# A change to a kernel

A Trainium2 kernel in raw Bass. Each change is traced through the code before it is run; then its result is given, and at the end why.

## The inputs

From the reference program:

~~~python
kernel_name = 'mk_decoder_preln_d1_seqx_r8_6490e1'
~~~

The reference program's inputs, by name, type and shape:

~~~text
x: float32 [16, 128, 256]
ctx_512: float32 [16, 128, 64]
L0_attn_Wr: float32 [256, 256]
L0_attn_br: float32 [256]
L0_attn_Wk: float32 [256, 256]
L0_attn_bk: float32 [256]
L0_attn_Wv: float32 [256, 256]
L0_attn_bv: float32 [256]
L0_attn_Wg: float32 [256, 256]
L0_attn_bg: float32 [256]
L0_attn_Wo: float32 [256, 256]
L0_attn_bo: float32 [256]
L0_attn_ln_g: float32 [256]
L0_attn_ln_b: float32 [256]
L0_attn_maa_k: float32 [256]
L0_attn_maa_v: float32 [256]
L0_attn_maa_r: float32 [256]
L0_attn_maa_g: float32 [256]
L0_attn_time_decay: float32 [32]
L0_attn_time_faaaa: float32 [32]
L0_xattn_Wq: float32 [256, 256]
L0_xattn_Wkv_expand: float32 [512, 64]
L0_xattn_Wout: float32 [256, 256]
L0_ffn_router_w: float32 [8, 256]
L0_ffn_w_gate: float32 [8, 256, 176]
L0_ffn_w_up: float32 [8, 256, 176]
L0_ffn_w_down: float32 [8, 176, 256]
L0_ffn_sw_gate: float32 [256, 704]
L0_ffn_sw_up: float32 [256, 704]
L0_ffn_sw_down: float32 [704, 256]
L0_ffn_shared_gate_w: float32 [256]
~~~

## The kernel

This version passes the check below. Parts that the changes do not touch are left out, as marked.

~~~python
from contextlib import ExitStack
import concourse.bass as bass
from concourse import mybir
F32 = mybir.dt.float32
F32R = mybir.dt.float32r
BF16 = mybir.dt.bfloat16
I32 = mybir.dt.int32
ALU = mybir.AluOpType
ACT = mybir.ActivationFunctionType
AX = mybir.AxisListType.X
P = 128
NEG = -1.0e30
def decoder_layer(nc, x, ctx_in, Wr, br, Wk, bk, Wv, bv, Wg, bg, Wo, bo, ln_g, ln_b,
                  maa_k, maa_v, maa_r, maa_g, time_decay, time_faaaa, Wq, Wkv, Wout,
                  router_w, w_gate, w_up, w_down, sw_gate, sw_up, sw_down, shared_gate_w, out):
    B, T, C = x.shape
    H = time_decay.shape[0]
# ... lines 18 to 21 left out
    E, _, I = w_gate.shape
    SI = sw_gate.shape[1]
    KC = C // P
    GB = 4
    NG = B // GB
    GT = GB * T
    HT = GT // 2
    NR = E * I
    NF = NR + SI
    FB = -(-NF // P)
    FP = FB * P
    FN = 2 * FB
# ... lines 34 to 38 left out
    with es:
# ... lines 40 to 45 left out
        def sem(name):
            return es.enter_context(nc.semaphore(name))
# ... lines 48 to 53 left out
        wGh = sb("wGh", [P, KC, FP], F32R)
        wUh = sb("wUh", [P, KC, FP], F32R)
        wGl, rawG = sb_with_view("wGl", "rawG", [P, KC, FP])
        wUl, rawU = sb_with_view("wUl", "rawU", [P, KC, FP])
        wDl, rawD = sb_with_view("wDl", "rawD", [P, FB, C])
        wDh, rawS = sb_with_view("wDh", "rawS", [P, FB, C])
# ... lines 60 to 74 left out
        xTf, pexB = sb_with_view("xTf", "pexB", [P, 2, KC, GT])
        hT = sb("hT", [P, 2, 2, HT], F32R)
        res = sb("res", [P, 2, GB, C], F32)
        hb = sb("hb", [P, 2, HT], F32)
        CWS = 3
        cwb = sb("cwb", [P, CWS, HT], F32)
        st = sb("st", [P, 2, GB, 6], F32)
        mv = sb("mv", [P, 2, GB, 2], F32)
        ve = sb("ve", [P, 2, GB], F32)
        rstd = sb("rstd", [P, 2, GB], F32)
        nm = sb("nm", [P, XH], F32)
        nm2 = sb("nm2", [P, 4, 2, XH], BF16)
        nmT = sb("nmT", [P, P], BF16)
# ... lines 88 to 94 stand in the diff
        XX = A[:, 2048:3072].rearrange("p (k b t) -> p k b t", k=KC, b=GB)
        vt = tokx
        gact = A[:, 3072:4096].rearrange("p (k n) -> p k n", k=KC)
        VW = 4 * N
        vpad = A[:, 4096:5120].rearrange("p (s n) -> p s n", s=2)
        rbd = A[:, 5120:6144].rearrange("p (s j t) -> p s j t", s=2, j=4)
        R2 = 6144
        xnT = A[:, R2:R2 + KC * GB * (T + 1)].rearrange("p (k b t) -> p k b t", k=KC, b=GB)
        xm = A[:, R2 + 1032:R2 + 3080].rearrange("p (s n) -> p s n", s=4)
        cwT = A[0:E + 1, R2 + 3080:R2 + 3080 + GT]
        att = A[:, R2:R2 + 4096].rearrange("p (s n) -> p s n", s=8)
# ... lines 106 to 131 left out
        tok2 = A[:, 5120:6144].rearrange("p (b c) -> p b c", b=GB)
        S = sb("S", [P, 400], F32)
# ... lines 134 to 153 left out
        cwD = nc.dram_tensor("cw_rows", (NG, E + 1, GT), F32, kind="Internal").ap()
        PSB = es.enter_context(nc.psum_tensor("bank", [P, 8, 512], F32))
        PS = [PSB[:, i, :] for i in range(8)]
# ... lines 157 to 244 left out
        xTf_hi = sem("xTf_hi")
# ... lines 246 to 249 left out
        r_step = sem("r_step")
        r_exp = sem("r_exp")
        cw_ready = sem("cw_ready")
        cw_turned = sem("cw_turned")
# ... lines 254 to 260 stand in the diff
        h_scaled = sem("h_scaled")
        h_hi = sem("h_hi")
        h_lo = sem("h_lo")
        down_done = sem("down_done")
        x3_ready = sem("x3_ready")
        out_done = sem("out_done")
        R_EXP = 14
        R_STEPS = 20
# ... lines 269 to 278 left out
        W_BANK = [0, 1, 5, 6, 7, 0, 1, 6, 7]
# ... lines 280 to 288 left out
        FW = [(wGh, wGl, rawG, 0, FP), (wGh, wGl, rawG, 1, FP), (wUh, wUl, rawU, 0, NU), (wUh, wUl, rawU, 1, NU)]
        FD = [(0, 6), (6, RB), (RB, RB + SB)]
        NFW = len(FW) + len(FD) + 1
        def split_part(n, pool_side):
            if n < 4:
                hi, lo, raw, k, width = FW[n]
# ... lines 295 to 303 left out
        def packed(n):
            return n % FB == FB - 1
        def hidden(n):
            return slice(0, P // 2) if packed(n) else slice(0, P)
        def up_part(bank, n):
            return bank[P // 2:P, 0:HT] if packed(n) else bank[:, HT:GT]
        def split_hi(n):
            if n < 4:
                hi, lo, raw, k, width = FW[n]
                return hi[:, k, 0:width], raw[:, k, 0:width]
            if n < 7:
                j0, j1 = FD[n - 4]
                return wDh[:, j0:j1, :], rawD[:, j0:j1, :]
            return wDh[0:64, FB - 1, :], rawD[0:64, FB - 1, :]
        def expert_rows(j):
            cuts = sorted({j * P, min((j + 1) * P, NF)} | {n * I for n in range(1, E + 1) if j * P < n * I < (j + 1) * P})
            return [(a - j * P, b - j * P, min(a // I, E)) for a, b in zip(cuts, cuts[1:])]
        def cw_bank(g):
            return 6 if g + 1 < NG else 1
        CW_DMAS = [len(expert_rows(n % FB)) for n in range(FN)]
# ... lines 324 to 338 stand in the diff
            for p, k in (("a", 2), ("b", 1), ("c", 2)):
                COUNT[f"x{b}{p}"] = k
        assert sum(COUNT.values()) == TICKS
        def ticks_at(g, point):
            first = sum(COUNT[p] for p in POINTS[:POINTS.index(point)])
            return range(first, first + COUNT[point])
        SPLIT_AT_END = dict(act=("y0",) + tuple(f"x{b}b" for b in range(GB)), pool=("n2", "y0") + tuple(f"x{b}b" for b in range(GB)))
        def split_late(engine, g, n):
            return 1 <= n <= FN and not any(n - 1 == ticks_at(g, p)[-1] for p in SPLIT_AT_END[engine])
        HIGH_AT = dict(n1=(3, 4), n2=(5, 6, 7))
        LOW_AT = dict(n5=(1, 2, 3), x0a=(0, 4, 5), r2=(6, 7))
        LOW_POOL_AT = dict(n5=(3,), x1c=(4,), x3c=(5, 6))
        @block.sync
        def _(sp):
            sp.dma_start(tokx, x[0:GB].rearrange("b t c -> t b c")).then_inc(x_in, 16)
            sp.dma_start(td, time_decay.partition_broadcast(P)).then_inc(decay_in, 16)
            sp.dma_start(bvB[:], bv.partition_broadcast(P)).then_inc(bias_in, 16)
            for n, v in ((MR, maa_r), (MK, maa_k), (MV, maa_v), (MG, maa_g), (BR, br), (BK, bk), (BG, bg)):
                with nc.allow_non_contiguous_dma(reason="256 values"):
                    sp.dma_start(cols[:, n, :], v.rearrange("(k p) -> p k", p=P)).then_inc(row_in, 16)
            sp.dma_start(tf, time_faaaa.partition_broadcast(P)).then_inc(row_in, 16)
            for d in range(2):
                sp.dma_start(kv_raw[:, :, d, :], Wkv.rearrange("(o p) l -> p o l", p=P)).then_inc(w_in[W_KV], 16)
            sp.wait_ge(rw_zero, 1)
            sp.dma_start(rw_raw[0:E, :], router_w).then_inc(w_in[W_RT], 16)
            sp.dma_start(rw_raw[E:E + 1, :], shared_gate_w.unsqueeze(0)).then_inc(w_in[W_RT], 16)
            for n, v in ((LNG, ln_g), (LNB, ln_b)):
                with nc.allow_non_contiguous_dma(reason="256 values"):
                    sp.dma_start(cols[:, n, :], v.rearrange("(k p) -> p k", p=P)).then_inc(edge_in, 16)
            sp.dma_start(boB[:], bo.partition_broadcast(P)).then_inc(edge_in, 16)
            for n in range(W_EARLY):
                sp.wait_ge(w_in[n], 16)
            for w, (raw, we, ws) in enumerate(((rawG, w_gate, sw_gate), (rawU, w_up, sw_up))):
                for k in range(KC):
                    ks = slice(k * P, (k + 1) * P)
                    sp.dma_start(raw[:, k, 0:NR].rearrange("p (e i) -> p e i", e=E), we[:, ks, :].rearrange("e p i -> p e i")).then_inc(f_in[2 * w + k], 16)
                    if w == 0:
                        sp.dma_start(raw[:, k, NR:NF], ws[ks, :]).then_inc(f_in[k], 16)
                        sp.dma_start(raw[:, k, NF:FP], sw_up[ks, NU - NR:SI]).then_inc(f_in[k], 16)
                    else:
                        sp.dma_start(raw[:, k, NR:NU], ws[ks, 0:NU - NR]).then_inc(f_in[2 + k], 16)
            for n, ((j0, j1), src) in enumerate(zip(FD, (wd, wd, sw_down))):
                s0 = (j0 - (RB if j0 >= RB else 0)) * P
                sp.dma_start(rawD[:, j0:j1, :], src[s0:s0 + (j1 - j0) * P, :].rearrange("(j p) c -> p j c", p=P)).then_inc(f_in[4 + n], 16)
            sp.dma_start(rawD[0:64, FB - 1, :], sw_down[SB * P:SI, :]).then_inc(f_in[7], 16)
            def ffn_tick(f, n):
                c = f * FN + n
                if n < FN:
                    if c >= CWS:
                        sp.wait_ge(h_scaled, c - CWS + 1)
                    for a, b, e in expert_rows(n % FB):
                        hs = slice((n // FB) * HT, (n // FB + 1) * HT)
                        sp.dma_start(cwb[a:b, c % CWS, :], cwD[f, e, hs].partition_broadcast(b - a)).then_inc(cwb_in[c % CWS], 16)
                for half, when in ((0, FB + 8), (1, TICKS - 1)):
                    if n == when:
                        sp.wait_ge(x3_ready, f * 2 + half + 1)
                        bs = slice(f * GB + 2 * half, f * GB + 2 * half + 2)
                        sp.dma_start(out[bs].rearrange("b t c -> t b c"), res[:, f % 2, 2 * half:2 * half + 2, :]).then_inc(out_done, 16)
            def point(g, name):
                if g:
                    for n in ticks_at(g, name):
                        ffn_tick(g - 1, n)
            for g in range(NG):
                sp.wait_ge(ctx_turned, g)
                sp.dma_start(cx[:], ctx_in[g * GB:(g + 1) * GB].rearrange("b t c -> t b c")).then_inc(ctx_arrived, 16)
                if g >= 2:
                    sp.wait_ge(out_done, 32 * (g - 1))
                sp.dma_start(res[:, g % 2], x[g * GB:(g + 1) * GB].rearrange("b t c -> t b c")).then_inc(xres_in, 16)
                for name in ("n0", "n1", "n2", "n3", "n4", "n5"):
                    point(g, name)
                if g + 1 < NG:
                    sp.wait_ge(vpad_ready, g * 8 + 8)
                    sp.wait_ge(y_part, g * 8 + 8)
                    sp.dma_start(tokx, x[(g + 1) * GB:(g + 2) * GB].rearrange("b t c -> t b c")).then_inc(x_in, 16)
                for b in range(GB):
                    for p in "abc":
                        point(g, f"x{b}{p}")
                point(g, "y0")
                for name in ("r0", "r1", "r2", "r3"):
                    point(g, name)
# ... lines 419 to 435 stand in the diff
            done = [0]
            def made(ins):
                done[0] += 1
                ins.then_inc(consts, 1)
# ... lines 440 to 477 left out
            def receptance(g, u):
# ... lines 479 to 487 left out
                pool.tensor_tensor(rbd[:, u % 2, :, :], rT[:, m, b * T:(b + 1) * T].unsqueeze(1).to_broadcast([P, 4, T]),
                                   mcol[:].unsqueeze(2).to_broadcast([P, 4, T]), ALU.mult).then_inc(rbd_ready, 1)
# ... lines 490 to 500 left out
            def decay_cut_half(n):
                hs = slice(n * H // 2, (n + 1) * H // 2)
# ... lines 503 to 505 left out
            def diagonal(n):
                hs = slice(H // 2 + n * H // 4, H // 2 + (n + 1) * H // 4)
# ... lines 508 to 514 left out
            def low_part(f, n):
                c = f * FN + n
                pool.wait_ge(h_hi, c + 1)
                hr = hidden(n)
                pool.tensor_tensor(hT[hr, c % 2, 1, :], hb[hr, c % 2, :], hT[hr, c % 2, 0, :].bitcast(F32),
                                   ALU.subtract).then_inc(h_lo, 1)
            def ffn_tick(f, n):
                if split_late("pool", f + 1, n):
                    low_part(f, n - 1)
                if n < FN:
                    c = f * FN + n
                    pool.wait_ge(gu_used, c + 1)
                    pool.wait_ge(cwb_in[c % CWS], cwb_landed(f, n))
                    hr = hidden(n)
                    pool.tensor_tensor(hb[hr, c % 2, :], hb[hr, c % 2, :], cwb[hr, c % CWS, :], ALU.mult).then_inc(h_scaled, 1)
            def split_low(n):
                pool.wait_ge(f_hi, n + 1)
                hi, lo, raw = split_part(n, True)
                pool.tensor_tensor(lo, raw, hi.bitcast(F32), ALU.subtract).then_inc(f_lo[1], 1)
            def point(g, name):
                if g:
                    for n in ticks_at(g, name):
                        ffn_tick(g - 1, n)
                    if name in SPLIT_AT_END["pool"]:
                        low_part(g - 1, n)
                else:
                    for n in LOW_POOL_AT.get(name, ()):
                        if name == "n5":
                            pool.wait_ge(xn_ready[1], GB)
                        split_low(n)
            for g in range(NG):
# ... lines 546 to 556 left out
                pool.tensor_tensor(res[:, g % 2], res[:, g % 2], boB[:].unsqueeze(1).to_broadcast([P, GB, C]), ALU.add).then_inc(xbo_ready, 1)
# ... lines 558 to 570 left out
                for b in range(GB):
                    point(g, f"x{b}a")
                    point(g, f"x{b}b")
                    for i in range(4):
                        pool.wait_ge(p_exp, g * 16 + 4 * b + i + 1)
                        e3 = weights_of(g, b)[:, i, :].rearrange("p (h t) -> p h t", h=4)
                        pool.affine_select(out=e3, in_=e3, compare_op=ALU.is_ge, fill=0.0, base=0,
                                           pattern=[[0, 4], [1, T]], channel_multiplier=-1).then_inc(p_ready, 1)
# ... lines 579 to 582 left out
                    point(g, f"x{b}c")
                point(g, "y0")
                layer_rstd(2, g)
                for name in ("r0", "r1", "r2", "r3"):
                    point(g, name)
# ... lines 588 to 608 stand in the diff
                act.dma_start(sq_raw[n], src.rearrange("(o p) i -> p o i", p=P)).then_inc(w_in[n], 16)
            act.wait_ge(decay_in, 16)
            act.activation(td, td, ACT.Exp).then_inc(td_exp, 1)
            def take_weight(n, dst):
                act.wait_ge(w_tp, n + 1)
                act.activation(dst, PS[W_BANK[n]][:, :].rearrange("p (i o) -> p i o", i=KC), ACT.Copy).then_inc(w_taken, 1)
# ... lines 615 to 617 left out
            def mixed_input(g):
                act.wait_ge(xn_turned[0], g * 4 + 4)
                act.wait_ge(edge_zero, g + 1)
                act.activation(xnT[:, 0, :, 1:T + 1], PS[2][:, :].rearrange("p (b t) -> p b t", b=GB), ACT.Copy).then_inc(xnT_act, 1)
# ... lines 622 to 630 left out
            def take_g(g):
                for m in range(2):
                    act.wait_ge(proj_done, g * 8 + 6 + m + 1)
                    act.activation(gact[:, m, :], PS[4 if m == 0 else 2][:, :], ACT.Silu, bias=cols[:, BG, m:m + 1]).then_inc(g_ready, 1)
            def pad_v(g, u):
                half, b = u // 4, u % 4
# ... lines 637 to 642 left out
                act.activation(vpad[:, u % 2, :].rearrange("p (h n) -> p h n", n=VW)[:, :, 0:N],
                               vt[:, b, half * P:(half + 1) * P].rearrange("p (h n) -> p h n", n=N), ACT.Copy).then_inc(vpad_ready, 1)
            def take_y(g, e):
# ... lines 646 to 648 left out
                act.activation(y_part_of(e), PS[4][:, 0:QT], ACT.Copy).then_inc(y_copied, 1)
                act.activation(y_sq, PS[4][:, 0:QT], ACT.Square).then_inc(y_squared, 1)
            def high_part(f, n):
                c = f * FN + n
                act.wait_ge(h_scaled, c + 1)
                if c >= 2:
                    act.wait_ge(down_done, c - 1)
                act.activation(hT[hidden(n), c % 2, 0, :], hb[hidden(n), c % 2, :], ACT.Copy).then_inc(h_hi, 1)
            def ffn_tick(f, n):
                if split_late("act", f + 1, n):
                    high_part(f, n - 1)
                if n < FN:
                    c = f * FN + n
                    act.wait_ge(gu_ready, c + 1)
# ... lines 663 to 673 stand in the diff
                    act.wait_ge(w_tp, 9)
                hi, raw = split_hi(n)
                act.activation(hi, raw, ACT.Copy).then_inc(f_hi, 1)
            def point(g, name):
                if g:
                    for n in ticks_at(g, name):
                        ffn_tick(g - 1, n)
                    if name in SPLIT_AT_END["act"]:
                        if name[0] == "x":
                            act.activation(spare, mhalf[:, 0:1], ACT.Exp).then_inc(exp_table, 1)
                        high_part(g - 1, n)
                else:
                    for n in HIGH_AT.get(name, ()):
                        split_high(n)
# ... lines 688 to 709 left out
            act.activation(wK[:], PS[W_BANK[W_KV]][:, :], ACT.Copy).then_inc(w_taken, 1)
            act.wait_ge(w_tp, W_RT + 1)
            act.activation(wR[:], PS[W_BANK[W_RT]][:, 0:KC * (E + 2)].rearrange("p (k e) -> p k e", k=KC), ACT.Copy).then_inc(w_taken, 1)
            take_g(0)
            for g in range(NG):
# ... lines 715 to 728 left out
                act.activation(cT, PS[0][:, 0:HT], ACT.Copy).then_inc(cT_ready, 1)
# ... lines 730 to 742 left out
                act.activation(xT1[:, 0, :], PS[1][:, :], ACT.Copy).then_inc(xT1_act, 1)
                point(g, "n5")
                for m in range(2):
                    act.wait_ge(qp_ready, g * 2 + m + 1)
                    act.activation(qT[:, m, :], PS[3 + m][:, :], ACT.Copy, scale=float(XD) ** -0.5).then_inc(q_ready, 1)
                if g == 0:
                    act.activation(spare, mhalf[:, 0:1], ACT.Exp).then_inc(exp_table, 1)
                def take_maxima(b):
                    act.wait_ge(nm_turned, g * 4 + b + 1)
                    act.activation(nmT[:], PS[score_base(g, b)].bitcast(BF16)[:, 0:P], ACT.Copy).then_inc(nmT_ready, 1)
# ... lines 753 to 760 left out
                def first_heads(b):
# ... lines 762 to 765 left out
                    act.activation(rec, src, ACT.Copy, scale=xcol[:, 1:2]).then_inc(o_copied, 1)
                    act.activation(yT[:, :, b * T:(b + 1) * T], src.rearrange("p (m t) -> p m t", m=KC), ACT.Copy, scale=xcol[:, 0:1]).then_inc(o_copied, 1)
# ... lines 768 to 783 left out
                        if b == GB - 1 and g + 1 < NG:
                            mixed_input(g + 1)
                        first_heads(b)
                if g == 0:
# ... lines 788 to 797 stand in the diff
                    take_rk(g + 1, 0)
                act.wait_ge(route_made, g + 1)
                act.activation(lgT, PS[0][:, 0:P], ACT.Copy).then_inc(route_copied, 1)
                if g + 1 < NG:
                    take_rk(g + 1, 1)
                act.wait_ge(r_step, g * R_STEPS + R_EXP)
                act.activation(r_e[:], r_z[:], ACT.Exp).then_inc(r_exp, 1)
# ... lines 805 to 823 stand in the diff
            def turn_weight(n):
                pe.wait_ge(w_in[n], 32 if n in (W_KV, W_RT) else 16)
                if n in W_SINCE:
                    pe.wait_ge(w_taken, taken_by_act(W_SINCE[n]))
                bank = PS[W_BANK[n]]
                if n == W_KV:
                    for o in range(4):
                        last = nc.tensor.transpose(bank[:, o * P:(o + 1) * P], kv_raw[:, o].rearrange("p d l -> p (d l)"), ident[:])
                elif n == W_RT:
# ... lines 833 to 841 left out
            def turn_norm(s, g, src, bank):
                for b in range(GB):
                    pe.wait_ge(xn_ready[s], g * 4 + b + 1)
                    for k in range(KC):
                        last = nc.tensor.transpose(PS[bank + k][:, b * T:(b + 1) * T], src[:, b, k * P:(k + 1) * P], ident[:])
                    last.then_inc(xn_turned[s], 1)
# ... lines 848 to 853 left out
            RING = [4, 2, 3]
            def project(g, i):
                for m in range(2):
                    n = 2 * i + m
                    bank = PS[RING[n % 3]]
# ... lines 859 to 866 left out
                    for k in range(KC):
# ... lines 868 to 874 left out
                        else:
                            last = mm(bank[:, :], wA[:, i, k, m * P:(m + 1) * P], xm[:, c % 4, :], start=k == 0, stop=k == 1)
                    last.then_inc(proj_done, 1)
            def three(out_ap, wh, wl, xh, xl, start, stop, skip=False):
                mm(out_ap, wh, xh, start=start, stop=False, skip_group_check=skip)
                mm(out_ap, wh, xl, start=False, stop=False, skip_group_check=skip)
                return mm(out_ap, wl, xh, start=False, stop=stop, skip_group_check=skip)
            def gate_up(f, n):
                c, hf, j = f * FN + n, n // FB, n % FB
                js, t = slice(j * P, (j + 1) * P), slice(hf * HT, (hf + 1) * HT)
                if n == 0:
# ... lines 886 to 898 stand in the diff
                        break
                    for k in range(KC):
                        last = three(bank[:, a:a + HT], wh[:, k, js], wl[:, k, js], xTf[:, 0, k, t], xTf[:, 1, k, t],
                                     k == 0, k == 1, True)
                last.then_inc(gu_ready, 1)
            def down(f, n):
                c, hf, j = f * FN + n, n // FB, n % FB
# ... lines 906 to 912 stand in the diff
                    t = slice(b * T, (b + 1) * T)
                    o = PS[7][:, b * C:(b + 1) * C]
                    mm(o, hi[:, t], wDh[hr, j, :], start=(j == 0 and b == 0), stop=False, skip_group_check=True)
# ... lines 916 to 921 stand in the diff
                if 2 <= n < FN + 2:
                    down(f, n - 2)
            def point(g, name):
                if g:
                    for n in ticks_at(g, name):
                        ffn_tick(g - 1, n)
# ... lines 928 to 943 left out
            for g in range(NG):
                def scores(u):
# ... lines 946 to 954 left out
                    for i in range(4):
# ... lines 956 to 958 left out
                        elif n == 4 and g >= 2:
                            pe.wait_ge(gu_used, (g - 1) * FN)
                        elif n == 5 and g:
                            pe.wait_ge(cwT_ready, g)
                        elif n == 6 and g >= 2:
                            pe.wait_ge(x3_ready, (g - 1) * 2)
                        rows = slice(32 * i, 32 * i + 32)
                        mm(PS[SCORE_BANKS[n % 7]][:, :], kT[rows, m, t], rbd[rows, u % 2, :, :], start=True, stop=True).then_inc(s_ready, 1)
# ... lines 967 to 978 left out
                def variance(e):
                    m, pair = e // 2, e % 2
# ... lines 981 to 1002 left out
                for m in range(2):
                    for e in range(2):
                        rows = slice(L * e, L * e + L)
                        mm(PS[1 + e][:, m * HT:(m + 1) * HT], wK[rows, m * P:(m + 1) * P], cT[rows, :], start=m == 0, stop=True,
                           skip_group_check=True).then_inc(kp_ready, 1)
# ... lines 1008 to 1023 left out
                for m in range(2):
                    for b in range(GB):
                        rows = slice(32 * b, 32 * b + 32)
                        last = mm(PS[spread + b][:, m * P:(m + 1) * P], headsel[rows, m, :], gn_y[rows, :], start=True, stop=True,
                                  skip_group_check=True)
# ... lines 1029 to 1062 left out
                def query_scores(b):
                    t = slice(b * T, (b + 1) * T)
                    for i in range(4):
# ... lines 1066 to 1073 left out
                        mm(PS[score_base(g, b) + i][:, :], identb[:], maskS[:].unsqueeze(1).to_broadcast([P, 4, P]), start=True, stop=False,
                           skip_group_check=True)
                        if b == 0 and i == 2:
                            pe.wait_ge(q_ready, g * 2 + 2)
                    for m in range(2):
                        for i in range(4):
                            rows = slice(32 * i, 32 * i + 32)
                            mm(PS[score_base(g, b) + i][:, m * 2 * P:(m + 1) * 2 * P], qT[rows, m, t], kbd[rows, m, :, t], start=False, stop=True,
                               skip_group_check=True).then_inc(x_scored, 1)
# ... lines 1083 to 1086 left out
                def key_scores(b):
# ... lines 1088 to 1094 left out
                    for h in range(4):
                        for i in range(4):
                            rows = slice(32 * i, 32 * i + 32)
                            last = mm(PS[score_base(g, b) + i][:, h * T:(h + 1) * T], kbd[rows, h // 2, h % 2, t], qT[rows, h // 2, t], start=False, stop=True,
                                      skip_group_check=True)
# ... lines 1100 to 1136 left out
                else:
                    for b in range(GB):
# ... lines 1139 to 1144 left out
                        if b == GB - 1 and g + 1 < NG:
                            pe.wait_ge(p_exp, g * 16 + 16)
                            turn_norm(0, g + 1, tokx, 2)
                        attend(b)
                if g == 0:
                    turn_norm(0, 1, tokx, 2)
                point(g, "y0")
# ... lines 1152 to 1168 stand in the diff
                for k in range(KC):
                    for z in range(2):
                        for b in range(GB):
                            last = mm(PS[0][32 * b:32 * b + E + 2, 0:P], wR[:, k, :], xTf[:, z, k, b * T:(b + 1) * T].bitcast(F32),
                                      start=k == 0 and z == 0, stop=k == 1 and z == 1, skip_group_check=True)
                last.then_inc(route_made, 1)
# ... lines 1175 to 1189 stand in the diff
                last.then_inc(cw_turned, 1)
# ... lines 1191 to 1202 stand in the diff
            def pair(bank):
                return bank[:, :].rearrange("p (b c) -> p b c", b=2)
            def half_stats(s, src, q):
                i = 0 if s == 0 else 1
                for b in (2 * q, 2 * q + 1):
                    nc.vector.bn_stats(st[:, i, b, :], src[:, b, :]).then_inc(ln_stats[s], 1)
            def half_means(s, g, q):
# ... lines 1210 to 1213 left out
                if q:
                    dve.wait_ge(ln_mean[s], g * 4 + GB)
                    ts(ve[:, i, :], mv[:, i, :, 1], LN_EPS, None, ALU.add).then_inc(ln_var[s], 1)
            def layer_stats(s, g, src):
# ... lines 1218 to 1224 left out
                ts(ve[:, i, :], mv[:, i, :, 1], LN_EPS, None, ALU.add).then_inc(ln_var[s], 1)
            def layer_apply(s, g, src, dst, batches=range(GB)):
                i = 0 if s == 0 else 1
                dve.wait_ge(ln_rstd[s], g + 1)
                for b in batches:
                    ts(dst[:, b, :], src[:, b, :], mv[:, i, b, 0:1], rstd[:, i, b:b + 1], ALU.subtract, ALU.mult).then_inc(xn_ready[s], 1)
            nc.vector.memset(rw_raw, 0.0).then_inc(rw_zero, 1)
            dve.wait_ge(consts, HEADVAR_MADE)
            nc.vector.tensor_reduce(mcol[:], headvar[:, 0, 0:P // N].rearrange("p (q j) -> p j q", j=4), AX, ALU.add).then_inc(head_step, 1)
            dve.wait_ge(head_step, 1)
            ts(mcol[:], mcol[:], float(N), None, ALU.mult).then_inc(mask_cols, 1)
            dve.wait_ge(mask_cols, 1)
            nc.vector.tensor_reduce(xcol[:], mcol[:].rearrange("p (w j) -> p w j", w=2), AX, ALU.add).then_inc(mask_cols, 1)
            dve.wait_ge(td_exp, 1)
            ts(td, td, 1.0e30, -1.0, ALU.min, ALU.mult).then_inc(td_neg, 1)
# ... lines 1240 to 1243 left out
            nc.vector.tensor_reduce(b_mean, bv_head, AX, ALU.add).then_inc(head_step, 1)
            dve.wait_ge(head_step, 2)
            ts(b_mean, b_mean, 1.0 / N, None, ALU.mult).then_inc(head_step, 1)
            layer_apply(0, 0, tokx, tokx)
            dve.wait_ge(head_step, 3)
            tt(bv_head, bv_head, b_mean.unsqueeze(2).to_broadcast([P, H, N]), ALU.subtract).then_inc(head_step, 1)
            def input_differences(g):
                dve.wait_ge(xn_turned[0], g * 4 + 4)
                dve.wait_ge(edge_zero, g + 1)
                nc.vector.tensor_copy(xnT[:, 1, :, 1:T + 1], PS[3][:, :].rearrange("p (b t) -> p b t", b=GB)).then_inc(xnT_dve, 1)
                dve.wait_ge(xnT_act, g + 1)
                tt(XX[:, 0], xnT[:, 0, :, 0:T], xnT[:, 0, :, 1:T + 1], ALU.subtract).then_inc(xx_ready, 1)
                dve.wait_ge(xnT_dve, g + 1)
                tt(XX[:, 1], xnT[:, 1, :, 0:T], xnT[:, 1, :, 1:T + 1], ALU.subtract).then_inc(xx_ready, 1)
            def mixed_input(g, c):
# ... lines 1259 to 1263 left out
                stt(xm[:, c % 4, :].rearrange("p (b t) -> p b t", b=GB), XX[:, k], cols[:, MR + i, k:k + 1],
                    xnT[:, k, :, 1:T + 1], ALU.mult, ALU.add).then_inc(xm_ready, 1)
# ... lines 1266 to 1296 left out
            def ffn_tick(f, n):
                if n - 2 in (FB - 1, FN - 1):
                    half = (n - 2) // FB
# ... lines 1300 to 1307 left out
            def point(g, name):
                if g:
                    for n in ticks_at(g, name):
                        ffn_tick(g - 1, n)
                else:
                    for n in LOW_AT.get(name, ()):
                        dve.wait_ge(f_hi, n + 1)
                        hi, lo, raw = split_part(n, False)
                        tt(lo, raw, hi.bitcast(F32), ALU.subtract).then_inc(f_lo[0], 1)
            for g in range(NG):
# ... lines 1318 to 1407 left out
                def attended(b):
# ... lines 1409 to 1413 left out
                    tt(yT[:, :, b * T:(b + 1) * T], PS[attend_bank(g, b)][:, 0:2 * P].rearrange("p (m t) -> p m t", m=KC),
                       rec.rearrange("p (m t) -> p m t", m=KC), ALU.mult).then_inc(yT_ready, 1)
                def second_heads(b):
                    src, y3 = PS[4][:, 2 * P:4 * P], yT[:, :, b * T:(b + 1) * T]
                    dve.wait_ge(o_copied, ((g - 1) * 4 + b) * 2 + 2)
                    stt(rec, src, xcol[:, 0:1], rec, ALU.mult, ALU.add).then_inc(sums_ready, 1)
                    stt(y3, src.rearrange("p (m t) -> p m t", m=KC), xcol[:, 1:2], y3, ALU.mult, ALU.add).then_inc(o_taken, 1)
                def normalised(b):
# ... lines 1422 to 1428 left out
                    tt(y3, y3, rec.rearrange("p (m t) -> p m t", m=KC), ALU.mult).then_inc(yT_ready, 1)
# ... lines 1430 to 1466 left out
                for q in range(2):
                    dve.wait_ge(wout_ready, g * 2 + q + 1)
                    tt(X[:, 2 * q:2 * q + 2, :], pair(PS[q]), X[:, 2 * q:2 * q + 2, :], ALU.add).then_inc(x2_ready, 1)
# ... lines 1470 to 1472 left out
                if g:
                    ffn_tick(g - 1, ticks_at(g, "r0")[0])
                if g + 1 < NG:
                    mixed_input(g + 1, 0)
                layer_apply(2, g, X, tok2)
                if g:
# ... lines 1479 to 1491 stand in the diff
                    for c in range(4, 8):
                        mixed_input(g + 1, c)
                steps = [0]
                def step(ins):
                    steps[0] += 1
                    ins.then_inc(r_step, 1)
                    dve.wait_ge(r_step, g * R_STEPS + steps[0])
# ... lines 1499 to 1513 left out
                step(ts(r_z[:, :, 1], lg[:, :, E], -1.0, None, ALU.mult))
                assert steps[0] == R_EXP
# ... lines 1516 to 1518 left out
                step(ts(r_d, r_e, 1.0, None, ALU.add))
                step(nc.vector.reciprocal(r_w, r_d))
                step(tt(r_z[:, :, 0], r_e[:, :, 0], r_w[:, :, 0], ALU.mult))
                step(tt(r_o1, r_o1, over(r_w[:, :, 0], E), ALU.mult))
                step(tt(r_o2, r_o2, over(r_z[:, :, 0], E), ALU.mult))
# ... lines 1524 to 1542 stand in the diff
          'L0_attn_maa_r', 'L0_attn_maa_g', 'L0_attn_time_decay', 'L0_attn_time_faaaa', 'L0_xattn_Wq', 'L0_xattn_Wkv_expand',
          'L0_xattn_Wout', 'L0_ffn_router_w', 'L0_ffn_w_gate', 'L0_ffn_w_up', 'L0_ffn_w_down', 'L0_ffn_sw_gate',
          'L0_ffn_sw_up', 'L0_ffn_sw_down', 'L0_ffn_shared_gate_w']
def kernel(**inputs):
    import numpy as np
# ... lines 1548 to 1560 left out
~~~

## The check

Each version is built for the chip and then run in the instruction-level simulator with its race detector on. The run must end, and the outputs must be finite and agree with the reference within bounds. A version can fail by a data race, a semaphore race, a deadlock, NaN or inf, wrong values, a read of memory that it has not written, or a refusal by the build. The simulator fills memory that was never written with NaN and refuses most reads of bytes that still belong to an earlier tile.

## Change 1, to the kernel above

~~~diff
--- before.py
+++ after.py
@@ -88,7 +88,7 @@
         cx = sb("cx", [P, GB, L], F32)
         at_A = -(-nc.sbuf_base // 32) * 32
         A = sb("A", [P, 10240], F32)
-        hT_last = nc.alloc_sbuf_tensor_at("hT_last", [P, 6, 2, HT], F32R, offset=at_A)
+        hT_last = nc.alloc_sbuf_tensor_at("hT_last", [P, 3, 2, GT], F32R, offset=at_A)
         rT = A[:, 0:1024].rearrange("p (m t) -> p m t", m=KC)
         kT = A[:, 1024:2048].rearrange("p (m t) -> p m t", m=KC)
         tokx = A[:, 2048:3072].rearrange("p (b c) -> p b c", b=GB)
@@ -254,7 +254,15 @@
         cwT_ready = sem("cwT_ready")
         cw_out = sem("cw_out")
         cwb_in = [sem(f"cwb_in{s}") for s in range(CWS)]
-        last_cwb_in = [sem(f"last_cwb_in{s}") for s in range(8)]
+        last_cwb_in = [sem(f"last_cwb_in{s}") for s in range(4)]
+        last_gate = sem("last_gate")
+        last_up = sem("last_up")
+        last_silu = sem("last_silu")
+        last_used = sem("last_used")
+        last_scaled = sem("last_scaled")
+        last_hi = sem("last_hi")
+        last_lo = sem("last_lo")
+        last_down = sem("last_down")
         gu_ready = sem("gu_ready")
         silu_done = sem("silu_done")
         gu_used = sem("gu_used")
@@ -324,15 +332,14 @@
         def cwb_landed(g, n):
             c = g * FN + n
             return 16 * sum(CW_DMAS[m % FN] for m in range(c % CWS, c + 1, CWS))
-        LAST_C = (NG - 1) * FN
-        AHEAD = 10
-        SILU_AHEAD = 8
-        LAST_BANKS = [5, 6, 2, 3, 4]
-        LAST_HB, LAST_HT, LAST_CW = 12, 6, 8
-        hb_last = A[:, R2:R2 + LAST_HB * HT].rearrange("p (s n) -> p s n", s=LAST_HB)
-        cwb_last = A[:, LAST_HT * 2 * HT:LAST_HT * 2 * HT + LAST_CW * HT].rearrange("p (s n) -> p s n", s=LAST_CW)
-        def last_cwb_landed(n):
-            return 16 * sum(CW_DMAS[m] for m in range(n % LAST_CW, n + 1, LAST_CW))
+        AHEAD = 5
+        LAST_PAIRS = [(5, 6), (2, 3), (4, 0)]
+        LAST_SUMS = (7, 1)
+        LAST_HB, LAST_HT, LAST_CW = 6, 3, 4
+        hb_last = A[:, R2:R2 + LAST_HB * GT].rearrange("p (s n) -> p s n", s=LAST_HB)
+        cwb_last = A[:, LAST_HT * 2 * GT:LAST_HT * 2 * GT + LAST_CW * GT].rearrange("p (s n) -> p s n", s=LAST_CW)
+        def last_cwb_landed(j):
+            return 16 * sum(CW_DMAS[m] for m in range(j % LAST_CW, j + 1, LAST_CW))
         POINTS = ["n0", "n1", "n2", "n3", "n4", "n5"] + [f"x{b}{p}" for b in range(GB) for p in "abc"] + ["y0", "r0", "r1", "r2", "r3"]
         COUNT = dict(n0=1, n1=2, n2=2, n3=2, n4=1, n5=1, y0=2, r0=2, r1=1, r2=1, r3=1)
         for b in range(GB):
@@ -419,17 +426,15 @@
                 sp.wait_ge(cwT_ready, g + 1)
                 sp.dma_start(cwD[g], cwT).then_inc(cw_out, 16)
                 sp.wait_ge(cw_out, 16 * (g + 1))
-            for n in range(FN):
-                if n >= LAST_CW:
-                    sp.wait_ge(h_scaled, LAST_C + n - LAST_CW + 1)
-                for a, b, e in expert_rows(n % FB):
-                    hs = slice((n // FB) * HT, (n // FB + 1) * HT)
-                    sp.dma_start(cwb_last[a:b, n % LAST_CW, :], cwD[NG - 1, e, hs].partition_broadcast(b - a)).then_inc(last_cwb_in[n % LAST_CW], 16)
-                if n == FN - 1:
-                    for half in range(2):
-                        sp.wait_ge(x3_ready, (NG - 1) * 2 + half + 1)
-                        bs = slice((NG - 1) * GB + 2 * half, (NG - 1) * GB + 2 * half + 2)
-                        sp.dma_start(out[bs].rearrange("b t c -> t b c"), res[:, (NG - 1) % 2, 2 * half:2 * half + 2, :]).then_inc(out_done, 16)
+            for j in range(FB):
+                if j >= LAST_CW:
+                    sp.wait_ge(last_scaled, j - LAST_CW + 1)
+                for a, b, e in expert_rows(j):
+                    sp.dma_start(cwb_last[a:b, j % LAST_CW, :], cwD[NG - 1, e].partition_broadcast(b - a)).then_inc(last_cwb_in[j % LAST_CW], 16)
+            for half in range(2):
+                sp.wait_ge(x3_ready, (NG - 1) * 2 + half + 1)
+                bs = slice((NG - 1) * GB + 2 * half, (NG - 1) * GB + 2 * half + 2)
+                sp.dma_start(out[bs].rearrange("b t c -> t b c"), res[:, (NG - 1) % 2, 2 * half:2 * half + 2, :]).then_inc(out_done, 16)
             sp.wait_ge(out_done, 32 * NG)
         @block.gpsimd
         def _(pool):
@@ -588,21 +593,11 @@
                 if g + 1 < NG:
                     receptance(g + 1, 0)
                     receptance(g + 1, 1)
-            def scale_last(n):
-                hr = hidden(n)
-                h = hb_last[hr, n % LAST_HB, :]
-                pool.wait_ge(gu_used, LAST_C + n + 1)
-                pool.wait_ge(last_cwb_in[n % LAST_CW], last_cwb_landed(n))
-                pool.tensor_tensor(h, h, cwb_last[hr, n % LAST_CW, :], ALU.mult).then_inc(h_scaled, 1)
-            scale_last(0)
-            scale_last(1)
-            for n in range(FN):
-                if n + 2 < FN:
-                    scale_last(n + 2)
-                pool.wait_ge(h_hi, LAST_C + n + 1)
-                hr = hidden(n)
-                pool.tensor_tensor(hT_last[hr, n % LAST_HT, 1, :], hb_last[hr, n % LAST_HB, :],
-                                   hT_last[hr, n % LAST_HT, 0, :].bitcast(F32), ALU.subtract).then_inc(h_lo, 1)
+            for j in range(FB):
+                hr = hidden(j)
+                pool.wait_ge(last_hi, j + 1)
+                pool.tensor_tensor(hT_last[hr, j % LAST_HT, 1, :], hb_last[hr, j % LAST_HB, :],
+                                   hT_last[hr, j % LAST_HT, 0, :].bitcast(F32), ALU.subtract).then_inc(last_lo, 1)
         @block.scalar
         def _(act):
             for n, src in enumerate(sq):
@@ -663,11 +658,14 @@
                     if c >= 2:
                         act.wait_ge(h_lo, c - 1)
                     act.activation(hb[hidden(n), c % 2, :], PS[5 + c % 2][hidden(n), 0:HT], ACT.Silu).then_inc(silu_done, 1)
-            def silu_last(n):
-                act.wait_ge(gu_ready, LAST_C + n + 1)
-                if n >= LAST_HB:
-                    act.wait_ge(h_lo, LAST_C + n - LAST_HB + 1)
-                act.activation(hb_last[hidden(n), n % LAST_HB, :], PS[LAST_BANKS[n % 5]][hidden(n), 0:HT], ACT.Silu).then_inc(silu_done, 1)
+            def silu_last(j):
+                if packed(j):
+                    act.wait_ge(last_up, j + 1)
+                else:
+                    act.wait_ge(last_gate, j + 1)
+                if j >= LAST_HB:
+                    act.wait_ge(last_lo, j - LAST_HB + 1)
+                act.activation(hb_last[hidden(j), j % LAST_HB, :], PS[LAST_PAIRS[j % 3][0]][hidden(j), :], ACT.Silu).then_inc(last_silu, 1)
             def split_high(n):
                 act.wait_ge(f_in[n], 48 if n < 2 else 32 if n < 4 else 16)
                 if n == 4:
@@ -788,10 +786,13 @@
                     mixed_input(1)
                 point(g, "y0")
                 point(g, "r0")
-                point(g, "r1")
+                if g + 1 < NG:
+                    point(g, "r1")
                 act.wait_ge(xn_turned[2], g * 4 + 4)
                 for k in range(2):
                     act.activation(xTf[:, 0, k, :], PS[k][:, :], ACT.Copy).then_inc(xTf_hi, 1)
+                if g == NG - 1:
+                    point(g, "r1")
                 point(g, "r2")
                 point(g, "r3")
                 if g + 1 < NG:
@@ -805,19 +806,19 @@
                 if g + 1 < NG:
                     take_g(g + 1)
                 if g == NG - 1:
-                    for n in range(3):
-                        silu_last(n)
+                    for j in range(2):
+                        silu_last(j)
                 act.wait_ge(cw_turned, g + 1)
                 act.activation(cwT, PS[cw_bank(g)][0:E + 1, :], ACT.Copy).then_inc(cwT_ready, 1)
-            for n in range(3, SILU_AHEAD):
-                silu_last(n)
-            for n in range(FN):
-                act.wait_ge(h_scaled, LAST_C + n + 1)
-                if n >= LAST_HT:
-                    act.wait_ge(down_done, LAST_C + n - LAST_HT + 1)
-                act.activation(hT_last[hidden(n), n % LAST_HT, 0, :], hb_last[hidden(n), n % LAST_HB, :], ACT.Copy).then_inc(h_hi, 1)
-                if n + SILU_AHEAD < FN:
-                    silu_last(n + SILU_AHEAD)
+            for j in range(2, AHEAD):
+                silu_last(j)
+            for j in range(FB):
+                act.wait_ge(last_scaled, j + 1)
+                if j >= LAST_HT:
+                    act.wait_ge(last_down, 2 * (j - LAST_HT + 1))
+                act.activation(hT_last[hidden(j), j % LAST_HT, 0, :], hb_last[hidden(j), j % LAST_HB, :], ACT.Copy).then_inc(last_hi, 1)
+                if j + AHEAD < FB:
+                    silu_last(j + AHEAD)
         @block.tensor
         def _(pe):
             mm = nc.tensor.matmul
@@ -886,13 +887,7 @@
                     pe.wait_ge(xTf_hi, f * 2 + 2)
                     pe.wait_ge(xTf_lo, f * 2 + 2)
                 bank = PS[5 + c % 2]
-                if f == NG - 1:
-                    bank = PS[LAST_BANKS[n % 5]]
-                    if n < 2:
-                        pe.wait_ge(gu_used, c - 1)
-                    elif n >= 5:
-                        pe.wait_ge(gu_used, c - 4)
-                elif c >= 2:
+                if c >= 2:
                     pe.wait_ge(gu_used, c - 1)
                 for a, wh, wl in ((0, wGh, wGl), (HT, wUh, wUl)):
                     if a and packed(n):
@@ -906,7 +901,7 @@
                 if j == 0 and c:
                     pe.wait_ge(x3_ready, f * 2 + hf)
                 pe.wait_ge(h_lo, c + 1)
-                h2 = hT[:, c % 2] if f < NG - 1 else hT_last[:, n % LAST_HT]
+                h2 = hT[:, c % 2]
                 hr = hidden(n)
                 hi, lo = h2[hr, 0, :], h2[hr, 1, :]
                 for b in range(2):
@@ -916,6 +911,34 @@
                     mm(o, hi[:, t], wDl[hr, j, :], start=False, stop=False, skip_group_check=True)
                     last = mm(o, lo[:, t], wDh[hr, j, :], start=False, stop=j == FB - 1, skip_group_check=True)
                 last.then_inc(down_done, 1)
+            def last_gate_up(j, up):
+                js = slice(j * P, (j + 1) * P)
+                if j >= 3:
+                    pe.wait_ge(last_used, j - 2)
+                elif j == 0:
+                    pe.wait_ge(gu_used, (NG - 1) * FN - 1 + up)
+                elif j == 2 and up:
+                    pe.wait_ge(r_step, (NG - 1) * R_STEPS + 1)
+                wh, wl = (wUh, wUl) if up else (wGh, wGl)
+                for k in range(KC):
+                    last = three(PS[LAST_PAIRS[j % 3][up]][:, :], wh[:, k, js], wl[:, k, js], xTf[:, 0, k, :], xTf[:, 1, k, :], k == 0, k == 1)
+                last.then_inc(last_up if up or packed(j) else last_gate, 1)
+            def last_down_part(j, half):
+                if half == 0:
+                    if j == 0:
+                        pe.wait_ge(x3_ready, (NG - 1) * 2)
+                    pe.wait_ge(last_lo, j + 1)
+                elif j == 0:
+                    pe.wait_ge(cwT_ready, NG)
+                hr = hidden(j)
+                hi, lo = hT_last[hr, j % LAST_HT, 0, :], hT_last[hr, j % LAST_HT, 1, :]
+                for b in range(2):
+                    t = slice((2 * half + b) * T, (2 * half + b + 1) * T)
+                    o = PS[LAST_SUMS[half]][:, b * C:(b + 1) * C]
+                    mm(o, hi[:, t], wDh[hr, j, :], start=(j == 0 and b == 0), stop=False, skip_group_check=True)
+                    mm(o, hi[:, t], wDl[hr, j, :], start=False, stop=False, skip_group_check=True)
+                    last = mm(o, lo[:, t], wDh[hr, j, :], start=False, stop=j == FB - 1, skip_group_check=True)
+                last.then_inc(last_down, 1)
             def ffn_tick(f, n):
                 if n < FN:
                     gate_up(f, n)
@@ -1152,17 +1175,18 @@
                 halves = 2 if g else 4
                 out_projection(yT, [(yT_ready, g * 4 + halves), (yT_ready, g * 4 + halves)], wX[:, 1], (0, 1), wout_ready)
                 point(g, "r0")
+                assert not g or ticks_at(g, "r1")[0] == FN - 1
+                if g and g + 1 < NG:
+                    gate_up(g - 1, FN - 1)
+                turn_norm(2, g, tok2, 0)
+                if g == NG - 1:
+                    gate_up(g - 1, FN - 1)
                 if g:
-                    n = ticks_at(g, "r1")[0]
-                    assert n == FN - 1
-                    gate_up(g - 1, n)
-                turn_norm(2, g, tok2, 0)
-                if g:
-                    down(g - 1, n - 2)
+                    down(g - 1, FN - 3)
                 if g + 1 < NG:
                     project(g + 1, 0)
-                point(g, "r2")
                 if g + 1 < NG:
+                    point(g, "r2")
                     point(g, "r3")
                 pe.wait_ge(xTf_hi, g * 2 + 2)
                 pe.wait_ge(xTf_lo, g * 2 + 2)
@@ -1175,15 +1199,18 @@
                 if g + 1 < NG:
                     project(g + 1, 1)
                 else:
-                    point(g, "r3")
+                    point(g, "r2")
                 pe.wait_ge(route_copied, g + 1)
                 nc.tensor.transpose(PS[0][:, P:2 * P], lgT, ident[:]).then_inc(route_ready, 1)
                 if g + 1 < NG:
                     project(g + 1, 2)
                     project(g + 1, 3)
                 if g == NG - 1:
-                    for n in range(4):
-                        gate_up(g, n)
+                    last_gate_up(0, 0)
+                    last_gate_up(0, 1)
+                    point(g, "r3")
+                    last_gate_up(1, 0)
+                    last_gate_up(1, 1)
                 pe.wait_ge(cw_ready, g + 1)
                 for b in range(GB):
                     last = nc.tensor.transpose(PS[cw_bank(g)][0:E + 1, b * T:(b + 1) * T], cw[:, b, :], ident[:])
@@ -1191,12 +1218,17 @@
                 if g == 0:
                     pe.wait_ge(f_lo[0], NFW)
                     pe.wait_ge(f_lo[1], NFW - 1)
-            for n in range(4, AHEAD):
-                gate_up(NG - 1, n)
-            for n in range(FN):
-                if n + AHEAD < FN:
-                    gate_up(NG - 1, n + AHEAD)
-                down(NG - 1, n)
+            for j in range(2, AHEAD):
+                for up in range(2):
+                    last_gate_up(j, up)
+            for j in range(FB - 3):
+                for up in range(1 if packed(j + AHEAD) else 2) if j + AHEAD < FB else ():
+                    last_gate_up(j + AHEAD, up)
+                for half in range(2):
+                    last_down_part(j, half)
+            for half in range(2):
+                for j in range(FB - 3, FB):
+                    last_down_part(j, half)
         @block.vector
         def _(dve):
             tt, ts, stt = nc.vector.tensor_tensor, nc.vector.tensor_scalar, nc.vector.scalar_tensor_tensor
@@ -1479,13 +1511,15 @@
                     ffn_tick(g - 1, ticks_at(g, "r0")[1])
                 if g + 1 < NG:
                     mixed_input(g + 1, 1)
-                point(g, "r1")
                 if g + 1 < NG:
+                    point(g, "r1")
                     for c in range(2, 4):
                         mixed_input(g + 1, c)
                 for k in range(2):
                     dve.wait_ge(xTf_hi, g * 2 + k + 1)
                     tt(xTf[:, 1, k, :], PS[k][:, :], xTf[:, 0, k, :].bitcast(F32), ALU.subtract).then_inc(xTf_lo, 1)
+                if g == NG - 1:
+                    point(g, "r1")
                 point(g, "r2")
                 point(g, "r3")
                 if g + 1 < NG:
@@ -1524,19 +1558,29 @@
                 step(tt(cw[:, :, 0:E], r_o1, r_o2, ALU.add))
                 assert steps[0] == R_STEPS, steps[0]
                 nc.vector.tensor_copy(cw[:, :, E:E + 1], r_w[:, :, 1:2]).then_inc(cw_ready, 1)
-            def product_last(n):
-                dve.wait_ge(silu_done, LAST_C + n + 1)
-                h = hb_last[hidden(n), n % LAST_HB, :]
-                tt(h, h, up_part(PS[LAST_BANKS[n % 5]], n), ALU.mult).then_inc(gu_used, 1)
+            def product_last(j):
+                dve.wait_ge(last_silu, j + 1)
+                dve.wait_ge(last_up, j + 1)
+                gate, up = LAST_PAIRS[j % 3]
+                h = hb_last[hidden(j), j % LAST_HB, :]
+                tt(h, h, PS[gate][P // 2:P, :] if packed(j) else PS[up][:, :], ALU.mult).then_inc(last_used, 1)
+            def scale_last(j):
+                h = hb_last[hidden(j), j % LAST_HB, :]
+                dve.wait_ge(last_used, j + 1)
+                dve.wait_ge(last_cwb_in[j % LAST_CW], last_cwb_landed(j))
+                tt(h, h, cwb_last[hidden(j), j % LAST_CW, :], ALU.mult).then_inc(last_scaled, 1)
             def residual_last(half):
-                dve.wait_ge(down_done, LAST_C + (half + 1) * FB)
+                dve.wait_ge(last_down, 2 * FB - 3 if half == 0 else 2 * FB)
                 r = res[:, (NG - 1) % 2, 2 * half:2 * half + 2, :]
-                tt(r, pair(PS[7]), r, ALU.add).then_inc(x3_ready, 1)
-            for n in range(FN):
-                product_last(n)
-                if n == FB - 1 + AHEAD:
-                    residual_last(0)
-            residual_last(1)
+                tt(r, pair(PS[LAST_SUMS[half]]), r, ALU.add).then_inc(x3_ready, 1)
+            for j in range(AHEAD - 1):
+                product_last(j)
+            for j in range(FB):
+                scale_last(j)
+                if j + AHEAD - 1 < FB:
+                    product_last(j + AHEAD - 1)
+            for half in range(2):
+                residual_last(half)
     return nc
 INPUTS = ['x', 'ctx_512', 'L0_attn_Wr', 'L0_attn_br', 'L0_attn_Wk', 'L0_attn_bk', 'L0_attn_Wv', 'L0_attn_bv', 'L0_attn_Wg',
           'L0_attn_bg', 'L0_attn_Wo', 'L0_attn_bo', 'L0_attn_ln_g', 'L0_attn_ln_b', 'L0_attn_maa_k', 'L0_attn_maa_v',
~~~

### Trace

1. The diff, in order.
- `hT_last` changes from [P,6,2,HT] to [P,3,2,GT], still at `at_A`.
- `last_cwb_in` shrinks to 4, and eight `last_*` semaphores are added.
- Constants: AHEAD 5, LAST_PAIRS (5,6),(2,3),(4,0), LAST_SUMS (7,1), six `hb_last` slots and four `cwb_last` slots, all GT wide.
- SP tail: broadcast loads for FB blocks instead of FN chunks, then two stores.
- Pool tail: only the low part remains; scaling moves to DVE.
- ACT: `silu_last(j)`; for the last g, `point(g, "r1")` moves behind the two `xTf` writes; new tail.
- PE: `gate_up` and `down` lose their last-group branches. `last_gate_up` and `last_down_part` are added. For g == NG-1, `gate_up(g - 1, FN - 1)` moves behind `turn_norm(2, g, tok2, 0)` and r2, r3 move later. New tail.
- DVE: r1 moves behind the `xTf_lo` writes for the last g; new product, scale and residual routines.

2. Footprint. The bank view (b t) of 512 columns with GB = 4 gives T = 128, GT = 512, HT = 256. `hT_last` holds 3*2*512 = 3072 columns, A[0:3072]; before it was 6*2*256 = 3072. `cwb_last` is A[3072:5120] in both versions. `hb_last` is A[6144:9216] in both. `cwT` begins at 6144+3080 = 9224, above 9216. No range grows, so none of the three meets a new neighbour.

3. Counts in the PE tail. The first loop runs both halves for j = 0..FB-4, giving 2(FB-3) increments of `last_down`; half 0 then adds three, reaching 2FB-3, then half 1 reaches 2FB. `residual_last(0)` waits for 2FB-3 and `residual_last(1)` for 2FB, matching. ACT's slot reuse waits for 2(j-2): at j = 3 that is 2, both halves of j = 0; at j = FB-1 it is 2(FB-3), both halves of FB-4, which used the same slot. Every such count is reached before the split order starts.

4. Are the gate and up counts right for the packed block? `last_up if up or packed(j) else last_gate`: unpacked j gives one of each, and the packed j = FB-1 gives one `last_up` only. `silu_last` waits `last_up` for FB there, and `product_last` waits `last_up >= j + 1`. The lookahead emits one trip for a packed block. The counts agree.

5. Bank reuse in the tail. j >= 3 waits `last_used >= j - 2`, the product of j-3, the previous user of that pair; that product itself waited for the Silu read. Pair 0's gate bank 5 waits for `gu_used` (NG-1)*FN-1, the product of chunk n = FN-2, whose c is even and so sits in bank 5. The up bank 6 waits for one more, chunk FN-1. Bank 0 at j = 2 waits for the first router step of the last group. Bank 1 waits for `cwT_ready >= NG`, ACT's read of `cw_bank`. Bank 7 waits for the previous residual.

6. Tail slots. `hb_last` slot reuse at j = 6 waits for `last_lo` 1, the Pool read of j = 0; ACT's high read of it precedes that, and DVE's work on it does too. `cwb_last` reuse at j = 4 waits for `last_scaled` 1, the DVE read. Each load increments the semaphore of its own slot, and the next block's loads on a slot are issued only after the previous block's were consumed. DVE's scale waits for `last_used` and its chain has completion waits. The legality is plain: SBUF operands for Pool, one PSUM input for the product.

7. Can the moved last-group points deadlock? PE reaches `gate_up(NG-2, FN-1)` needing `gu_used` c-1, the product of n = FN-3, made at DVE's first r0 tick. ACT's `xTf` copies need only `xn_turned[2]`. DVE then writes low parts and runs r1, whose Silu needs PE's FN-1 gate and up, already issued. PE's r2 needs `h_lo`, fed by ACT r1 and r2, which sit before ACT's `route_made` wait. DVE's r3 residual needs PE's r3, which is behind `last_gate_up(0, 1)`; that needs the chunk FN-1 product, made at DVE r1. No cycle is visible.

8. What does the moved `gate_up` read? It issues `three(bank[:, a:a + HT], wh[:, k, js], wl[:, k, js], xTf[:, 0, k, t], xTf[:, 1, k, t], ...)`. `xTf` is `[P, 2, KC, GT]`, with the 2 being high and low, so there is a single copy shared by consecutive groups. For f = NG-2, n = FN-1, hf = 1, the read is columns 256..511 of both k, both parts, and these must be group NG-2's values.

9. Who overwrites it next? ACT for g = NG-1: `act.wait_ge(xn_turned[2], g * 4 + 4)` and then `act.activation(xTf[:, 0, k, :], PS[k][:, :], ACT.Copy)`, all 512 columns. Before the change two things ordered this after the read. PE issued `gate_up(g - 1, n)` before `turn_norm`, and the Trainium skill's TensorE page states that matmuls complete in program order, so the last `xn_turned[2]` increment implied the read was over. ACT also ran r1 first, whose Silu waits `gu_ready` for chunk FN-1.

10. Does either survive for g = NG-1? PE now runs `turn_norm(2, g, tok2, 0)`, whose fourth batch raises `xn_turned[2]` to g*4+4, and only afterwards `gate_up(g - 1, FN - 1)`. ACT's `point(g, "r1")` now stands after the copies. The only wait inside this `gate_up` is `gu_used >= c - 1`, before its matmuls, satisfied by an older product. `xTf_hi` and `xTf_lo` are awaited inside it only when n == 0. So nothing orders ACT's write of columns 256..511 with PE's reads. DVE has the same gap: its low subtraction waits for `xTf_hi` only, then writes `xTf[:, 1, k, :]`, while its r1, with `silu_done` behind the chunk, has moved after it.

11. Could an elided line close it? The ACT hunk is contiguous from r0 to the copies, as is the PE hunk from r0 through `gate_up`. Groups below NG-1 keep the old order, so this arises once, in the last group. Besides the race, the matmuls can take group NG-1 activations for part of group NG-2's shared up/gate chunk, but that depends on timing.

12. Weighing: tail counts, slots and banks hold, and no hang appears. The unordered pair on `xTf` between PE's moved `gate_up(NG-2, FN-1)` and ACT's copy, with DVE's low write alongside, exists on every schedule. The race detector is expected to report it before any comparison of outputs.

Verdict before the run: it fails with a data race (chance of passing: 4 in 100).

### Result

The version failed with a data race.

~~~text
RaceCondition: Single-core race (core 0)
WRITE(xTf) without proper synchronization with prior op READ(xTf) which is PE instruction #3972, but this WRITE is only synchronized with PE instructions through #3969.
Prior Instruction I-7419 :  PE Matmult out=[dt.float32@bank_set+3072:[[4096, 128], [1, 256]]] in=[dt.float32r@xTf_set+256:[[2048, 128], [1, 256]], dt.float32r@wGl_set+2048:[[4352, 128], [1, 128]]] start_tensor_calc=False stop_tensor_calc=False tile_size=(128, 128) tile_position=(0, 0) 
Current Instruction I-2548 : ACT Activation wait:S[xn_turned2]>=16 out=[dt.float32r@xTf_set:[[2048, 128], [1, 512]]] in=[dt.float32@bank_set:[[4096, 128], [1, 512]], 0, 1, 0] func=ActivationFunctionType.Copy  update:S[xTf_hi]++1
~~~

## Trying a fix

Step 10 found it: ACT's `xTf` copy, `xn_turned2` >= 16, is synchronized through PE #3969, but the moved `gate_up(g - 1, FN - 1)` reads `xTf` at #3972. Issuing that call before `turn_norm` restores coverage and also orders DVE's low write through `xTf_hi`.

~~~diff
--- before.py
+++ after.py
@@ -1177,9 +1177,7 @@
                 point(g, "r0")
                 assert not g or ticks_at(g, "r1")[0] == FN - 1
-                if g and g + 1 < NG:
+                if g:
                     gate_up(g - 1, FN - 1)
                 turn_norm(2, g, tok2, 0)
-                if g == NG - 1:
-                    gate_up(g - 1, FN - 1)
                 if g:
                     down(g - 1, FN - 3)
~~~

The last `xn_turned[2]` increment now follows every matmul of `gate_up(g - 1, FN - 1)`, so both ACT's copies and DVE's later subtractions are ordered. The early call needs only the FN-3 product, made at DVE's first r0 tick, so it adds no cycle. ACT and DVE may keep r1 late. No count or space changes. The main risk is a fault hidden in the new tail, such as bank 0 reuse resting on a router step in left-out lines. Chance of passing: 86 in 100.

The patched version passed the check.

The pass confirms that the earlier `gate_up` closes the race and adds no deadlock in the simulator; the patched version was not run on a chip. It cures the fault but gives up the last group's turn of the norm ahead of chunk FN-1. A wait by ACT for `gu_ready` of (NG-1)*FN before the copies could keep that. "made at DVE's first r0 tick" rests on left-out lines.

## Why change 1 failed

The TensorE page says matmuls complete in program order, so an increment covers only the PE work issued up to it. Before the change `gate_up` stood ahead of the last `xn_turned[2]` increment, and ACT's earlier r1 waited for the chunk as well. A chip would be exposed too: the overview page calls unsynchronised access to the same memory a real hazard, and group 3 values could enter group 2's chunk (not run).

The trace in hindsight. Step 10 decided it, with steps 8 and 9 supplying the single `xTf` copy and the two lost orderings.

Step 7 is false in a detail: "PE's r2 needs `h_lo`, fed by ACT r1 and r2". PE's r2 tick is n = FN and runs `down(f, n - 2)`, chunk FN-2, whose high part is made at ACT's r1 tick, n = FN-1. ACT's r2 feeds PE's r3. Its claim about DVE's r0 product rests on left-out lines. The pass of the patched version supports the absence of a deadlock for the points that it leaves moved. It does not test `gate_up` behind the turn of the norm, which the patch moved back.

That pass also supports steps 2 to 6 in the simulator, though step 5 said nothing of banks 2 and 3 for j = 1 or of bank 4 for j = 2. The DVE gap in step 10 is real by the code and is not named by the message; the patched version orders that write as well.

To carry over. When an instruction that reads a single-copy buffer is moved behind the increment its next writer waits for, check whether a wait that still stands ahead of the write covers the read. A wait in work that the same change moved behind the write no longer counts.
